# A change to a kernel

A Trainium2 kernel in raw Bass. Each change is traced through the code before it is run; then its result is given, and at the end why.

## The inputs

From the reference program:

~~~python
kernel_name = 'mk_gnn_ffn_d2_gnn_r32_28da9c'
~~~

The reference program's inputs, by name, type and shape:

~~~text
x: float32 [256, 512]
src: int32 [4352]
dst: int32 [4352]
edge_attr_128: float32 [4352, 128]
L0_gnn_W: float32 [512, 512]
L0_gnn_b: float32 [512]
L0_gnn_diffusion_weights: float32 [4]
L0_ffn_gw1: float32 [512, 256]
L0_ffn_gb1: float32 [256]
L0_ffn_gw2: float32 [256, 8]
L0_ffn_gb2: float32 [8]
L0_ffn_we1: float32 [8, 512, 1024]
L0_ffn_be1: float32 [8, 1024]
L0_ffn_we2: float32 [8, 1024, 512]
L0_ffn_be2: float32 [8, 512]
L1_gnn_W1: float32 [512, 640]
L1_gnn_b1: float32 [512]
L1_gnn_W2: float32 [512, 512]
L1_gnn_b2: float32 [512]
L1_gnn_W_ih: float32 [1536, 512]
L1_gnn_W_hh: float32 [1536, 512]
L1_gnn_b_ih: float32 [1536]
L1_gnn_b_hh: float32 [1536]
L1_gnn_gamma: float32 [512]
L1_gnn_beta: float32 [512]
L1_gnn_run_mean: float32 [512]
L1_gnn_run_var: float32 [512]
L1_ffn_router_w: float32 [512, 8]
L1_ffn_router_b: float32 [8]
L1_ffn_Wi: float32 [8, 512, 2048]
L1_ffn_Wh: float32 [8, 512, 2048]
L1_ffn_b: float32 [8, 2048]
L1_ffn_Wo: float32 [8, 512, 512]
L1_ffn_bo: float32 [8, 512]
~~~

## The kernel

This version passes the check below. Parts that the changes do not touch are left out, as marked.

~~~python
import numpy as np
import concourse.bass as bass
from concourse import mybir
from contextlib import ExitStack
P = 128
T = 256
NT = T // P
D = 512
KB = D // P
E = 8
MORE = 2 * T // (P + 1)
EDGES = 4352
ET = EDGES // P
C = 512
EPS = 1e-5
RAW = 4
SPL = 4
HOT0 = 16
GRP = 4
NG = -(-ET // GRP)
HOT1 = 5
GATH = 5
SUMS = 2
MSG = 3
EAHEAD = 3
EBANKS = 4
FFN_IN, FFN_OUT = 2, 2
LSTM_IN, LSTM_OUT = 3, 1
def moe_order(layer, n_in, n_out):
    order = []
    for step in range(E + 1):
        if step < E:
            order += [(layer, "in", step, c) for c in range(n_in)]
        if step >= 1:
            order += [(layer, "out", step - 1, c) for c in range(n_out)]
    return order
FFN_ORDER = moe_order("ffn", FFN_IN, FFN_OUT)
LSTM_ORDER = moe_order("lstm", LSTM_IN, LSTM_OUT)
EC = FFN_IN + FFN_OUT
GNN_ORDER = [("gnn", "W1")] + [("gnn", "Whh", g) for g in range(3)] + [("gnn", "W2")] \
    + [("gnn", "Wih", g) for g in range(3)]
ORDER = [("L0", "W")] + FFN_ORDER + GNN_ORDER + LSTM_ORDER
CHUNK = {key: n for n, key in enumerate(ORDER)}
def moe_store(layer, n_in):
    return [(layer, "in", e, c) if c < n_in else (layer, "out", e, c - n_in)
            for e in range(E) for c in range(EC)]
STORE = [("L0", "W")] + moe_store("ffn", FFN_IN) + GNN_ORDER + moe_store("lstm", LSTM_IN)
PLACE = {key: n for n, key in enumerate(STORE)}
def build(nc, A, out, node_rows):
    f32, f32r, bf16, i32, u32 = (mybir.dt.float32, mybir.dt.float32r, mybir.dt.bfloat16,
                                 mybir.dt.int32, mybir.dt.uint32)
    ALU = mybir.AluOpType
    ACT = mybir.ActivationFunctionType
    AX = mybir.AxisListType.X
    ctx = ExitStack()
    with ctx:
        def sb(name, shape, dt=f32, stack=ctx):
            return stack.enter_context(nc.sbuf_tensor(name, shape, dt))
        def sem(name):
            return ctx.enter_context(nc.semaphore(name))
# ... lines 61 to 79 left out
        iota_b = sb("iota_b", [P, T], bf16)
        more_i = [sb(f"more_i{i}", [P, 1 + MORE], i32) for i in range(2)]
        rw = sb("rw", [P, KB, E])
        gb = sb("gb", [P, 2, E])
        with ExitStack() as st:
            g0_src_f = sb("g0_src_f", [P, ET], f32, st)
            g0_S = sb("g0_S", [P, HOT0, T], bf16, st)
# ... lines 87 to 101 left out
        with ExitStack() as st:
# ... lines 103 to 111 left out
            G = sb("G", [P, 2, NT, P], f32r, st)
            GT = sb("GT", [P, 3, T], f32r, st)
# ... lines 114 to 137 left out
            rank = sb("rank", [P, E], f32, st)
            picked = sb("picked", [P, MORE, E], f32, st)
            prod = sb("prod", [P, 2 * NT, E], f32, st)
            ids = sb("ids", [P, 1 + MORE], f32, st)
            more_pc = sb("more_pc", [P, MORE, 2 * NT], f32, st)
            sel_m = sb("sel_m", [2 * E, 2, P], f32, st)
            sel_more = sb("sel_more", [2 * E, MORE, P], f32r, st)
            b_raw = sb("b_raw", [2 * E, 3 * C], f32, st)
            b_out = sb("b_out", [E, D], f32, st)
            gw1 = sb("gw1", [P, KB, 256], f32, st)
            gb1 = sb("gb1", [P, 2], f32, st)
            gw2 = sb("gw2", [P, 2, E], f32, st)
        with ExitStack() as st:
            g1_xT_hi = sb("g1_xT_hi", [P, NT, KB, P], f32r, st)
            g1_xT_lo = sb("g1_xT_lo", [P, NT, KB, P], f32r, st)
# ... lines 153 to 159 left out
            galpha = sb("galpha", [4, 1], f32, st)
            with ExitStack() as st2:
                ea = sb("ea", [P, 3, GRP * P], f32, st2)
                ea_hi = sb("ea_hi", [P, 2, GRP * P], f32r, st2)
# ... lines 164 to 167 left out
                m_lo = sb("m_lo", [P, MSG, D], f32r, st2)
            with ExitStack() as st2:
                pad = sb("pad0", [P, 7, GRP * P], f32, st2)
                gb_raw = sb("gb_raw", [4, 3 * D], f32, st2)
                g1_it = sb("g1_it", [4, 3, P], f32, st2)
                g1_t = sb("g1_t", [4, 3, P], f32, st2)
            with ExitStack() as st2:
                S1 = sb("S1", [P, NT, D], f32, st2)
                agg = sb("agg", [P, NT, D], f32, st2)
# ... lines 177 to 187 left out
        B = [ctx.enter_context(nc.psum_tensor(f"bank{i}", [P, C], f32)) for i in range(8)]
        def quarters(bank):
            return bank[:, :].rearrange("p (k t) -> p k t", k=KB)
        def diffusion_bank(step, n):
            return 2 + NT * (step % 2) + n
# ... lines 193 to 211 left out
            def __init__(self, eng, s):
                self.eng, self.s, self.n = eng, s, 0
            def __call__(self, ins):
                self.n += 1
                ins.then_inc(self.s, 1)
                self.eng.wait_ge(self.s, self.n)
        def both_tiles(eng, n, first_tile, value, chunk):
            if n == 0:
                eng.wait_ge(first_tile, value)
            else:
                eng.wait_ge(chunk_used, chunk + 1)
        class Run:
            def __init__(self, name, layer):
# ... lines 225 to 232 left out
                self.xe_cut = sem(f"{name}_xe_cut")
                self.gt_sb = sem(f"{name}_gt_sb")
                self.gates = sem(f"{name}_gates")
                self.h_ok = sem(f"{name}_h_ok")
# ... lines 237 to 247 left out
            def chunk(self, kind, e, c):
                if e >= E:
                    return self.end + EC * (e - E) + (c if kind == "in" else self.n_in + c)
                return self.base + self.at[(self.tag, kind, e, c)]
            def used(self, q):
                return (chunk_used, q + 1) if q < self.end else (self.more_used, q - self.end + 1)
            def lo(self, q):
                return (lo_cut, q + 1) if q < self.end else (self.more_lo, q - self.end + 1)
            def last_in(self, e):
                return self.chunk("in", e, self.n_in - 1)
            def last_out(self, e):
                return self.chunk("out", e, self.n_out - 1)
        ffn, lstm = Run("ffn", 0), Run("lstm", 1)
        gate = {n: sem(f"gate_{n}") for n in (
            "hid_ps", "hid_sb", "lg_ps", "shift", "exp", "d", "dexp", "mask", "pos_ps", "route",
            "combT", "more", "xn_cut", "par", "rows")}
        g0 = {n: sem(f"g0_{n}") for n in ("hot", "used", "cnt", "turn_ps", "adj", "h_ps",
                                          "cur", "cut", "lo", "ps", "xT_hi", "wh")}
# ... lines 266 to 276 left out
        def _(sp):
# ... lines 278 to 280 left out
            def load(n, former_cut, arrived, source):
                if former_cut:
                    sp.wait_ge(*former_cut)
                sp.dma_start(raw[n % RAW][:, :, :], source).then_inc(arrived, 16)
            def main(keys):
                for key in keys:
                    n = CHUNK[key]
                    load(n, (lo_cut, n - RAW + 1) if n >= RAW else None, raw_in[n % RAW],
                         weights[PLACE[key], :, :, :])
            def more(run):
                sp.wait_ge(gate["more"], run.layer + 1)
                table = more_i[run.layer]
                number = sp.value_load(table[0:1, 0:1], min_val=0, max_val=MORE)
                for job in range(MORE):
                    with sp.If(number > job):
                        expert = sp.value_load(table[0:1, 1 + job:2 + job], min_val=0, max_val=E - 1)
                        for c in range(EC):
                            q = EC * job + c
                            first = PLACE[(run.tag, "in", 0, 0)] + c
                            load(run.end + q, run.lo(run.end + q - RAW), run.more_in[q % RAW],
                                 weights[bass.ds(expert * EC + first, 1), :, :, :]
                                 .rearrange("a p k c -> (a p) k c"))
                for job in range(MORE):
                    with sp.If(number > job):
                        sp.wait_ge(run.more_lo, EC * (job + 1))
            def edge_attr(g):
                if g >= 3:
                    sp.wait_ge(g1["ea_hi"], g - 2)
                    sp.wait_ge(g1["ea_lo"], g - 2)
                n = min(GRP, ET - g * GRP) * P
                sp.dma_start(ea[:, g % 3, 0:n], A["ea"][:, g * GRP * P:g * GRP * P + n]).then_inc(ea_in[g % 3], 16)
            main([("L0", "W")] + FFN_ORDER)
            more(ffn)
            main(GNN_ORDER[0:4])
            sp.wait_ge(layer_done, 2)
# ... lines 316 to 320 left out
            main(LSTM_ORDER)
            more(lstm)
            sp.wait_ge(layer_done, 4)
            sp.dma_start(out.rearrange("(n p) d -> p n d", p=P), x[:, :, :]).then_inc(out_done, 16)
# ... lines 325 to 335 left out
            def root(layer):
                pool.wait_ge(var_ok, layer + 1)
                pool.tensor_tensor(rstd[:, :], var_eps[:, :], minus_half[:, :], ALU.pow).then_inc(rstd_ok, 1)
            root(0)
            bn_link = Chain(pool, pool_chain)
            def moe_params(b_in, b_o):
                n = b_in.shape[1]
                pool.dma_start(b_raw[0:E, 0:n], b_in).then_inc(par1, 16)
                pool.dma_start(b_raw[E:2 * E, 0:n], b_in).then_inc(par1, 16)
                pool.dma_start(b_out[:, :], b_o).then_inc(par1, 16)
# ... lines 346 to 374 left out
            def hot(t):
                if t >= HOT1:
                    pool.wait_ge(g1["sum_ps"], t - HOT1 + 1)
                pool.tensor_scalar(onehot[:, t % HOT1, :], iota_t[:, :], dst_f[:, t:t + 1], None,
                                   ALU.is_equal).then_inc(g1["hot_even"], 1)
# ... lines 380 to 398 left out
        def _(act):
            def cut_hi(n):
                act.wait_ge(raw_in[n % RAW], 16 * (n // RAW + 1))
                if n >= SPL:
                    act.wait_ge(chunk_used, n - SPL + 1)
                act.activation(whi[n % SPL][:, :, :], raw[n % RAW][:, :, :], ACT.Copy).then_inc(hi_cut, 1)
            def more_hi(run, q):
                act.wait_ge(run.more_in[(q - run.end) % RAW], 16 * ((q - run.end) // RAW + 1))
                act.wait_ge(*run.used(q - SPL))
                act.activation(whi[q % SPL][:, :, :], raw[q % RAW][:, :, :], ACT.Copy)\
                   .then_inc(run.more_hi, 1)
            done = [0]
            def cut_to(n):
                while done[0] < n:
                    cut_hi(done[0])
                    done[0] += 1
            def xT_copy(layer, dst):
                for n in range(NT):
                    act.wait_ge(xt_ps, NT * layer + n + 1)
                    act.activation(dst[:, n, :, :], quarters(B[5 - n]), ACT.Copy).then_inc(xt_sb, 1)
            def experts(run):
                def cuts(upto):
                    cut_to(min(upto, run.base + len(run.order)))
                def xe(e):
                    act.wait_ge(run.gather_ps, e + 1)
                    act.activation(xe_hi[:, :, :], quarters(B[6]), ACT.Copy).then_inc(run.xe_cut, 1)
                def outputs(e):
                    act.wait_ge(*run.used(run.last_out(e)))
                    act.wait_ge(run.gt_sb, e + 1)
                    act.activation(y_hi[:, :], B[7][:, :], ACT.Copy,
                                   scale=wslot[:, e % 3:e % 3 + 1]).then_inc(run.y_cut, 1)
                def turned(e):
                    for b in range(run.banks_h):
                        act.wait_ge(run.hT_ps, run.banks_h * e + b + 1)
                        act.activation(hT_hi[:, KB * b:KB * b + KB, :], quarters(B[5 - b]),
                                       ACT.Copy).then_inc(run.hT_hi, 1)
                def results(e):
                    if run.layer == 0:
                        for c in range(2):
                            act.wait_ge(*run.used(run.chunk("in", e, c)))
                            act.activation(act3[:, c, :], B[2 + c][:, :], ACT.Gelu).then_inc(run.h_ok, 1)
                        return
                    for c, f in ((0, ACT.Sigmoid), (1, ACT.Tanh), (2, ACT.Sigmoid)):
                        act.wait_ge(*run.used(run.chunk("in", e, c)))
                        act.activation(act3[:, c, :], B[2 + c][:, :], f).then_inc(run.gates, 1)
                        if e + 1 < E and c < 2:
                            cuts(run.chunk("in", e, c) + SPL + 1)
                    act.wait_ge(run.h_ok, 2 * e + 1)
                    act.activation(act3[:, 1, :], act3[:, 0, :], ACT.Tanh).then_inc(run.gates, 1)
                def more_cuts(first, upto):
                    for q in range(max(first, run.end), upto):
                        more_hi(run, q)
                cuts(run.base + SPL)
                xe(0)
                for step in range(E):
                    if step >= 2:
                        outputs(step - 2)
                    if step >= 1:
                        turned(step - 1)
                    if step >= 2:
                        cuts(run.last_out(step - 2) + SPL + 1)
                    results(step)
                    if step + 1 < E:
                        xe(step + 1)
                    cuts(run.last_in(step) + SPL + 1)
                act.wait_ge(gate["more"], run.layer + 1)
                number = act.value_load(more_i[run.layer][0:1, 0:1], min_val=0, max_val=MORE)
                outputs(E - 2)
                turned(E - 1)
                with act.If(number > 0):
                    more_cuts(run.end, run.last_out(E - 2) + SPL + 1)
                    xe(E)
                outputs(E - 1)
                for e in range(E, E + MORE):
                    with act.If(number > e - E):
                        more_cuts(run.last_out(E - 2) + SPL + 1 if e == E else run.chunk("out", e, 0),
                                  run.last_out(e) + 1)
                        results(e)
                    if e + 1 < E + MORE:
                        with act.If(number > e + 1 - E):
                            xe(e + 1)
                    with act.If(number > e - E):
                        turned(e)
                    if e + 1 < E + MORE:
                        with act.If(number > e + 1 - E):
                            more_cuts(run.chunk("in", e + 1, 0), run.last_in(e + 1) + 1)
                    with act.If(number > e - E):
                        outputs(e)
            cut_to(1)
            for n in range(NT):
                act.wait_ge(xt_ps, n + 1)
                act.activation(g0_xT_hi[:, n, :, :], quarters(B[5 - n]), ACT.Copy).then_inc(g0["xT_hi"], 1)
            cut_to(2)
            for i in range(3):
                for n in range(NT):
                    act.wait_ge(g0["cur"], NT * i + n + 1)
                    act.activation(g0_hi[:, n, :], g0_cur[:, n, :], ACT.Copy).then_inc(g0["cut"], 1)
                if i == 0:
                    for n in range(NT):
                        for j in range(3):
                            act.activation(g0_wh[:, j, n, :], g0_h[:, n, :], ACT.Copy,
                                           scale=g0_w[:, 2 - j:3 - j]).then_inc(g0["wh"], 1)
                    cut_to(4)
            act.wait_ge(g1["bn"], 1)
            act.activation(g2v[:, :], g2v[:, :], ACT.Sqrt).then_inc(g1["bn"], 1)
            def gating(nth):
                act.wait_ge(xn_ok, NT * (2 * nth - 1) + NT)
                xT_copy(2 * nth - 1, xnT)
                cut_to(SPL if nth == 1 else CHUNK[LSTM_ORDER[0]] + SPL)
                act.activation(xn_hi[:, :, :], xn[:, :, :], ACT.Copy).then_inc(gate["xn_cut"], 1)
                act.wait_ge(par1, PAR1[nth - 1])
                n = 2 * C if nth == 1 else 3 * C
                act.activation(b_hi[:, 0:n], b_raw[:, 0:n], ACT.Copy).then_inc(gate["xn_cut"], 1)
                if nth == 1:
                    for b in range(2):
                        act.wait_ge(gate["hid_ps"], b + 1)
                        act.activation(hid[:, b, :], B[2 + b][:, 0:T],
                                       ACT.Relu, bias=gb1[:, b:b + 1]).then_inc(gate["hid_sb"], 1)
                    act.wait_ge(gate["shift"], 1)
                    act.activation(pr[:, :, :], lg[:, :, :], ACT.Exp).then_inc(gate["exp"], 1)
                act.wait_ge(gate["d"], nth)
                act.activation(tw[:, :, 1], tw[:, :, 0], ACT.Exp).then_inc(gate["dexp"], 1)
            gating(1)
            experts(ffn)
            first = CHUNK[("gnn", "W1")]
            cut_to(first + 2)
            for n in range(NT):
                act.wait_ge(xt_ps, 2 * NT + n + 1)
                act.activation(g1_xT_hi[:, n, :, :], quarters(B[5 - n]), ACT.Copy).then_inc(xt_sb, 1)
            act.wait_ge(par2, 16 * 7)
            act.activation(w1e_hi[:, :], w1e[:, :], ACT.Copy).then_inc(g1["w1e_hi"], 1)
            cut_to(first + 3)
            act.wait_ge(par3, 16 * 4)
            act.activation(gb_rows[:, :], gb_raw[:, :], ACT.Copy).then_inc(g1["rows"], 1)
            cut_to(first + SPL)
            def ea_cut(g):
                n = min(GRP, ET - g * GRP) * P
                act.wait_ge(ea_in[g % 3], 16 * (g // 3 + 1))
                if g >= 2:
                    act.wait_ge(g1["e_ps"], GRP * (g - 1))
                act.activation(ea_hi[:, g % 2, 0:n], ea[:, g % 3, 0:n], ACT.Copy).then_inc(g1["ea_hi"], 1)
            ea_cut(0)
            ea_cut(1)
            def gh_copy(g, n):
                both_tiles(act, n, g1["gh_ps"], g + 1, CHUNK[("gnn", "Whh", g)])
                act.activation(gh[:, n, g, :], B[(6, 2, 4)[g] + n][:, :], ACT.Copy).then_inc(g1["gh_sb"], 1)
# ... lines 545 to 579 left out
        def _(dve):
            link = Chain(dve, dve_chain)
            def cut_lo(n):
                dve.wait_ge(hi_cut, n + 1)
                dve.tensor_tensor(wlo[n % SPL][:, :, :], raw[n % RAW][:, :, :],
                                  whi[n % SPL][:, :, :].bitcast(f32), ALU.subtract).then_inc(lo_cut, 1)
            def more_lo(run, q):
                dve.wait_ge(run.more_hi, q - run.end + 1)
                dve.tensor_tensor(wlo[q % SPL][:, :, :], raw[q % RAW][:, :, :],
                                  whi[q % SPL][:, :, :].bitcast(f32), ALU.subtract).then_inc(run.more_lo, 1)
            done = [0]
            def cut_to(n):
                while done[0] < n:
                    cut_lo(done[0])
                    done[0] += 1
            def layernorm(layer, meanwhile=None):
                for n in range(NT):
                    link(dve.bn_stats(stats[:, n, :], x[:, n, :]))
                for n in range(NT):
                    link(dve.bn_aggr(mv[:, n, :], stats[:, n, :]))
                dve.tensor_scalar(var_eps[:, :], mv[:, :, 1], EPS, None, ALU.add).then_inc(var_ok, 1)
                if meanwhile:
                    cut_to(meanwhile)
                dve.wait_ge(rstd_ok, layer + 1)
                for n in range(NT):
                    dve.tensor_scalar(xn[:, n, :], x[:, n, :], mv[:, n, 0:1], rstd[:, n:n + 1],
                                      ALU.subtract, ALU.mult).then_inc(xn_ok, 1)
# ... lines 607 to 622 left out
            def edge_hots(first, last):
                for t in range(first, last):
                    if t >= HOT0:
                        dve.wait_ge(g0["used"], t - HOT0 + 1)
                    dve.tensor_scalar(g0_S[:, t % HOT0, :], iota_b[:, :], g0_src_f[:, t:t + 1], None,
                                      ALU.is_equal)
                    dve.tensor_scalar(g0_D[:, t % HOT0, :], iota_b[:, :], dst_f[:, t:t + 1], None,
                                      ALU.is_equal).then_inc(g0["hot"], 1)
# ... lines 631 to 730 left out
            def bias_rows(nth):
                n = (2 if nth == 1 else 3) * C
                dve.wait_ge(gate["xn_cut"], 2 * nth)
                dve.scalar_tensor_tensor(out=b_rows[:, 0:n], in0=b_hi[:, 0:n].bitcast(f32),
                                         scalar=alpha[:, 0:1], in1=b_raw[:, 0:n],
                                         op0=ALU.mult, op1=ALU.add).then_inc(gate["rows"], 1)
            def more_experts(nth):
                dve.wait_ge(gate["route"], nth)
                link(dve.tensor_tensor_scan(rank[:, :], tri[:, P:P + E], over[:, :], 0.0, ALU.mult, ALU.add))
                for job in range(MORE):
                    link(dve.scalar_tensor_tensor(out=picked[:, job, :], in0=rank[:, :], scalar=job + 1.0,
                                                  in1=over[:, :], op0=ALU.is_equal, op1=ALU.mult))
                    link(dve.tensor_tensor(prod[:, 0, :], picked[:, job, :], iota_t[:, 0:E], ALU.mult))
                    link(dve.tensor_reduce(ids[:, 1 + job:2 + job], prod[:, 0, :], AX, ALU.add))
                link(dve.tensor_copy(ids[:, 0:1], rank[:, E - 1:E]))
                dve.tensor_copy(more_i[nth - 1][:, :], ids[:, :]).then_inc(gate["more"], 1)
                dve.wait_ge(gate["more"], nth)
            def experts(run):
                more_link = Chain(dve, more_chain[run.layer])
                def cuts(upto):
                    cut_to(min(upto, run.base + len(run.order)))
                def build_g(e):
                    if e >= 2:
                        dve.wait_ge(run.turn_ps, e - 1)
                    for n in range(NT):
                        slot = posm[:, n, e:e + 1] if e < E else more_pc[:, e - E, n:n + 1]
                        ins = dve.tensor_scalar(G[:, e % 2, n, :], iota_t[:, 0:P] if e < E else iota_t[:, P:T],
                                                slot, None, ALU.is_equal)
                    ins.then_inc(run.g_built, 1)
                def xe(e):
                    dve.wait_ge(run.xe_cut, 2 * e + 1)
                    dve.tensor_tensor(xe_lo[:, :, :], quarters(B[6]), xe_hi[:, :, :].bitcast(f32),
                                      ALU.subtract).then_inc(run.xe_cut, 1)
                    dve.wait_ge(run.turn_ps, e + 1)
                    dve.tensor_copy(GT[:, e % 3, :], B[5][:, 0:T])
                    dve.tensor_copy(wslot[:, e % 3:e % 3 + 1], B[5][:, T:T + 1]).then_inc(run.gt_sb, 1)
                def outputs(e):
                    dve.wait_ge(run.y_cut, 2 * e + 1)
                    dve.wait_ge(run.gt_sb, e + 1)
                    dve.scalar_tensor_tensor(out=y_lo[:, :], in0=B[7][:, :], scalar=wslot[:, e % 3:e % 3 + 1],
                                             in1=y_hi[:, :].bitcast(f32), op0=ALU.mult,
                                             op1=ALU.subtract).then_inc(run.y_cut, 1)
                def turned(e):
                    for b in range(run.banks_h):
                        dve.wait_ge(run.hT_hi, run.banks_h * e + b + 1)
                        dve.tensor_tensor(hT_lo[:, KB * b:KB * b + KB, :], quarters(B[5 - b]),
                                          hT_hi[:, KB * b:KB * b + KB, :].bitcast(f32),
                                          ALU.subtract).then_inc(run.hT_lo, 1)
                def results(e):
                    if run.layer == 1:
                        if e + 1 < E:
                            cuts(run.chunk("in", e, 0) + SPL + 1)
                        dve.wait_ge(run.gates, 4 * e + 2)
                        dve.tensor_tensor(act3[:, 0, :], act3[:, 0, :], act3[:, 1, :], ALU.mult)\
                           .then_inc(run.h_ok, 1)
                        if e + 1 < E:
                            cuts(run.chunk("in", e, 1) + SPL + 1)
                        dve.wait_ge(run.gates, 4 * e + 4)
                        dve.tensor_tensor(act3[:, 2, :], act3[:, 2, :], act3[:, 1, :], ALU.mult)\
                           .then_inc(run.h_ok, 1)
                def more_cuts(first, upto):
                    for q in range(max(first, run.end), upto):
                        more_lo(run, q)
                def prepare(e):
                    job = e - E
                    for n in range(NT):
                        for i, table in enumerate((posm, comb)):
                            ins = dve.tensor_tensor(prod[:, NT * i + n, :], table[:, n, :],
                                                    picked[:, job, :], ALU.mult)
                    more_link(ins)
                    more_link(dve.tensor_reduce(more_pc[:, job, :], prod[:, :, :], AX, ALU.add))
                    expert = ids[0:2 * E, 1 + job:2 + job]
                    dve.tensor_scalar(sel_m[:, 0, :], sel_v[:, 0, :], expert, None, ALU.is_equal)
                    more_link(dve.tensor_scalar(sel_m[:, 1, :], sel_v[:, 0, :], float(E), expert,
                                                ALU.subtract, ALU.is_equal))
                    more_link(dve.tensor_tensor(sel_more[:, job, :], sel_m[:, 0, :], sel_m[:, 1, :], ALU.max))
                    build_g(e)
                build_g(0)
                build_g(1)
                bias_rows(run.layer + 1)
                cuts(run.base + SPL)
                xe(0)
                more_experts(run.layer + 1)
                for step in range(E):
                    if step >= 2:
                        outputs(step - 2)
                    if step >= 1:
                        turned(step - 1)
                    if step >= 2:
                        cuts(run.last_out(step - 2) + SPL + 1)
                    results(step)
                    if step + 1 < E:
                        xe(step + 1)
                    if step + 2 < E:
                        build_g(step + 2)
                    if step == 0:
                        comb_turned(run.layer + 1)
                    cuts(run.last_in(step) + SPL + 1)
                    if run.layer == 0 and step == 3:
                        dve.wait_ge(g1["bn"], 2)
                        dve.reciprocal(g2v[:, :], g2v[:, :]).then_inc(g1["bn"], 1)
                number = dve.value_load(more_i[run.layer][0:1, 0:1], min_val=0, max_val=MORE)
                outputs(E - 2)
                turned(E - 1)
                with dve.If(number > 0):
                    prepare(E)
                    more_cuts(run.end, run.last_out(E - 2) + SPL + 1)
                    xe(E)
                outputs(E - 1)
                for e in range(E, E + MORE):
                    if e + 1 < E + MORE:
                        with dve.If(number > e + 1 - E):
                            prepare(e + 1)
                    with dve.If(number > e - E):
                        more_cuts(run.last_out(E - 2) + SPL + 1 if e == E else run.chunk("out", e, 0),
                                  run.last_out(e) + 1)
                        results(e)
                    if e + 1 < E + MORE:
                        with dve.If(number > e + 1 - E):
                            xe(e + 1)
                    with dve.If(number > e - E):
                        turned(e)
                    if e + 1 < E + MORE:
                        with dve.If(number > e + 1 - E):
                            more_cuts(run.chunk("in", e + 1, 0), run.last_in(e + 1) + 1)
                    with dve.If(number > e - E):
                        outputs(e)
                dve.wait_ge(run.sum_ps, E)
                for e in range(E, E + MORE):
                    with dve.If(number > e - E):
                        dve.wait_ge(run.sum_ps, e + 1)
                for n in range(NT):
                    link(dve.tensor_tensor(x[:, n, :], x[:, n, :], B[n][:, :], ALU.add))
            def comb_turned(nth):
                dve.wait_ge(gate["combT"], 2 * nth - 1)
                dve.tensor_copy(combT[:, :], B[7][0:E, 0:T]).then_inc(gate["combT"], 1)
            gating(1)
            experts(ffn)
            dve.drain().then_inc(layer_done, 1)
            layernorm(2)
            first = CHUNK[("gnn", "W1")]
            cut_to(first + 1)
            dve.wait_ge(xt_sb, 3 * NT)
            for n in range(NT):
                dve.tensor_tensor(g1_xT_lo[:, n, :, :], quarters(B[5 - n]),
                                  g1_xT_hi[:, n, :, :].bitcast(f32), ALU.subtract).then_inc(xt_sb, 1)
            cut_to(first + 2)
            dve.wait_ge(gate["par"], 2)
            link(dve.tensor_scalar(galpha[:, :], node_id[0:4, 0:1], 2.0, -1.0, ALU.is_ge, ALU.mult))
            for i, row in ((2, 0.0), (1, 1.0)):
                link(dve.tensor_scalar(g1_t[:, i, :], g1_it[:, i, :], row, None, ALU.is_equal))
                link(dve.scalar_tensor_tensor(out=gsel[:, i, :], in0=g1_it[:, i, :], scalar=row + 2.0,
                                              in1=g1_t[:, i, :], op0=ALU.is_equal, op1=ALU.max))
            dve.tensor_scalar(gsel[:, 0, :], g1_it[:, 0, :], 0.0, None, ALU.is_ge).then_inc(g1["gsel"], 1)
            dve.wait_ge(par2, 16 * 7)
            for n in range(NT):
                both_tiles(dve, n, g1["a_ps"], 1, CHUNK[("gnn", "W1")])
                dve.tensor_tensor(A_sb[:, n, :], B[2 + n][:, :], b1[:, :], ALU.add).then_inc(g1["a_sb"], 1)
            dve.wait_ge(g1["rows"], 1)
            dve.scalar_tensor_tensor(out=gb_rows[:, :], in0=gb_rows[:, :].bitcast(f32),
                                     scalar=galpha[:, 0:1], in1=gb_raw[:, :],
                                     op0=ALU.mult, op1=ALU.add).then_inc(g1["rows"], 1)
            cut_to(first + SPL)
            dve.wait_ge(g1["w1e_hi"], 1)
            dve.tensor_tensor(w1e_lo[:, :], w1e[:, :], w1e_hi[:, :].bitcast(f32), ALU.subtract)\
               .then_inc(g1["w1e_lo"], 1)
            def ea_cut(g):
                n = min(GRP, ET - g * GRP) * P
                dve.wait_ge(g1["ea_hi"], g + 1)
                dve.tensor_tensor(ea_lo[:, g % 2, 0:n], ea[:, g % 3, 0:n],
                                  ea_hi[:, g % 2, 0:n].bitcast(f32), ALU.subtract).then_inc(g1["ea_lo"], 1)
# ... lines 902 to 904 left out
            def m_cut(t):
                dve.wait_ge(g1["m_hi"], t + 1)
                dve.scalar_tensor_tensor(out=m_lo[:, t % MSG, :], in0=mp[:, t % SUMS, :], scalar=0.0,
                                         in1=m_hi[:, t % MSG, :].bitcast(f32), op0=ALU.max,
                                         op1=ALU.subtract).then_inc(g1["m_lo"], 1)
            def hot(t):
                if t >= HOT1:
                    dve.wait_ge(g1["sum_ps"], t - HOT1 + 1)
                dve.tensor_scalar(onehot[:, t % HOT1, :], iota_t[:, :], dst_f[:, t:t + 1], None,
                                  ALU.is_equal).then_inc(g1["hot_odd"], 1)
# ... lines 915 to 975 left out
        def _(pe):
            def mm3(ps, xh, xl, wh, wl, first, last):
                pe.matmul(ps, xh, wh, start=first, stop=False)
                pe.matmul(ps, xh, wl, start=False, stop=False)
                return pe.matmul(ps, xl, wh, start=False, stop=last)
            def has_chunk(n):
                pe.wait_ge(lo_cut, n + 1)
            def turn_x(layer):
                for n in range(NT):
                    pe.wait_ge(xn_ok, NT * layer + n + 1)
                    for k in range(KB):
                        ins = pe.transpose(quarters(B[5 - n])[:, k, :], xn[:, n, k * P:(k + 1) * P], ident)
                    ins.then_inc(xt_ps, 1)
            pe.wait_ge(consts_ok, 1)
            turn_x(0)
            pe.wait_ge(xt_sb, NT)
            has_chunk(0)
            for n in range(NT):
                for k in range(KB):
                    ins = mm3(B[2 + n][:, :], g0_xT_hi[:, n, k, :], g0_xT_lo[:, n, k, :],
                              whi[0][:, k, :], wlo[0][:, k, :], k == 0, k == KB - 1)
                ins.then_inc(g0["h_ps"] if n == 0 else chunk_used, 1)
            for t in range(ET):
                pe.wait_ge(g0["hot"], t + 1)
                for n in range(NT):
                    ins = pe.matmul(B[n][:, 0:T], g0_S[:, t % HOT0, n * P:(n + 1) * P], g0_D[:, t % HOT0, :],
                                    start=t == 0, stop=t == ET - 1)
                ins.then_inc(g0["used"], 1)
            pe.wait_ge(g0["cnt"], NT)
            for a in range(NT):
                for b in range(NT):
                    ins = pe.transpose(B[6][:, b * T + a * P:b * T + (a + 1) * P],
                                       g0_cnt[:, a, b * P:(b + 1) * P], ident)
            ins.then_inc(g0["turn_ps"], 1)
            for i in range(3):
                for m in range(NT):
                    if i == 0:
                        pe.wait_ge(g0["adj"], m + 1)
                    pe.wait_ge(g0["lo"], NT * i + m + 1)
                    for n in range(NT):
                        lhs = g0_adj[:, m, n * P:(n + 1) * P]
                        ps = B[diffusion_bank(i, n)]
                        pe.matmul(ps[:, :], lhs, g0_hi[:, m, :], start=m == 0, stop=False)
                        ins = pe.matmul(ps[:, :], lhs, g0_lo[:, m, :], start=False, stop=m == NT - 1)
                        if m == NT - 1:
                            ins.then_inc(g0["ps"], 1)
            def gating(nth):
                turn_x(2 * nth - 1)
                pe.wait_ge(par1, PAR1[0])
                pe.wait_ge(xt_sb, NT * 2 if nth == 1 else 5 * NT)
                if nth == 1:
                    for b in range(2):
                        for k in range(KB):
                            ins = pe.matmul(B[2 + b][:, 0:T].rearrange("p (n t) -> p n t", n=NT),
                                            gw1[:, k, b * P:(b + 1) * P], xnT[:, :, k, :],
                                            start=k == 0, stop=k == KB - 1)
                        ins.then_inc(gate["hid_ps"], 1)
                    pe.wait_ge(gate["hid_sb"], 2)
                for n in range(NT):
                    for k in range(2 if nth == 1 else KB):
                        lhs = hid[:, k, n * P:(n + 1) * P] if nth == 1 else xnT[:, n, k, :]
                        rhs = gw2[:, k, :] if nth == 1 else rw[:, k, :]
                        ins = pe.matmul(B[6][:, n * E:(n + 1) * E], lhs, rhs, start=k == 0,
                                        stop=k == (2 if nth == 1 else KB) - 1)
                ins.then_inc(gate["lg_ps"], 1)
                pe.wait_ge(gate["mask"], nth)
                pe.matmul(B[6][:, 32:32 + E], tri[:, 0:P], mask[:, 0, :], start=True, stop=True)
                pe.matmul(B[6][:, 32 + E:32 + 2 * E], tri[:, P:T], mask[:, 0, :], start=True, stop=False)
                pe.matmul(B[6][:, 32 + E:32 + 2 * E], tri[:, 0:P], mask[:, 1, :], start=False, stop=True)
                pe.matmul(B[6][:, 64:64 + E], tri[:, P:T], mask[:, 0, :], start=True, stop=False)
                pe.matmul(B[6][:, 64:64 + E], tri[:, P:T], mask[:, 1, :], start=False, stop=True)\
                  .then_inc(gate["pos_ps"], 1)
            def biases(nth):
                pe.wait_ge(gate["route"], nth)
                for n in range(NT):
                    ins = pe.matmul(B[7][0:E, n * P:(n + 1) * P], comb[:, n, :], ident, start=True, stop=True)
                ins.then_inc(gate["combT"], 1)
                pe.wait_ge(gate["combT"], 2 * nth)
                for n in range(NT):
                    pe.matmul(B[n][:, :], combT[:, n * P:(n + 1) * P], b_out[:, :], start=True, stop=False,
                              skip_group_check=True)
            def experts(run):
                def gather(e):
                    pe.wait_ge(run.g_built, e + 1)
                    if e >= 1:
                        pe.wait_ge(run.xe_cut, 2 * e)
                        pe.wait_ge(run.gt_sb, e)
                        if e >= 2:
                            pe.wait_ge(run.hT_lo, run.banks_h * (e - 1))
                    for k in range(KB):
                        for n in range(NT):
                            pe.matmul(quarters(B[6])[:, k, :], xn_hi[:, n, k * P:(k + 1) * P],
                                      G[:, e % 2, n, :], start=n == 0, stop=False)
                            ins = pe.matmul(quarters(B[6])[:, k, :], xn_lo[:, n, k * P:(k + 1) * P],
                                            G[:, e % 2, n, :], start=False, stop=n == NT - 1)
                    ins.then_inc(run.gather_ps, 1)
                    for n in range(NT):
                        pe.transpose(B[5][:, n * P:(n + 1) * P], G[:, e % 2, n, :].bitcast(f32), ident)
                    for n in range(NT):
                        weight = comb[:, n, e:e + 1] if e < E else more_pc[:, e - E, NT + n:NT + n + 1]
                        ins = pe.matmul(B[5][:, T:T + 1], G[:, e % 2, n, :].bitcast(f32),
                                        weight, start=n == 0, stop=n == NT - 1)
                    ins.then_inc(run.turn_ps, 1)
                def first_product(e):
                    if e == 0:
                        pe.wait_ge(gate["rows"], run.layer + 1)
                    pe.wait_ge(run.xe_cut, 2 * e + 2)
                    for c in range(run.n_in):
                        if e >= 1 and c == 0:
                            pe.wait_ge(run.h_ok, 2 * e)
                        q = run.chunk("in", e, c)
                        pe.wait_ge(*run.lo(q))
                        rows = sel[:, e, :] if e < E else sel_more[:, e - E, :]
                        pe.matmul(B[2 + c][:, :], rows, b_rows[:, c * C:(c + 1) * C],
                                  start=True, stop=False)
                        for k in range(KB):
                            ins = mm3(B[2 + c][:, :], xe_hi[:, k, :], xe_lo[:, k, :],
                                      whi[q % SPL][:, k, :], wlo[q % SPL][:, k, :], False, k == KB - 1)
                        ins.then_inc(run.used(q)[0], 1)
                def weighted_sum(e):
                    pe.wait_ge(run.y_cut, 2 * e + 2)
                    pe.wait_ge(run.gt_sb, e + 1)
                    for n in range(NT):
                        lhs = GT[:, e % 3, n * P:(n + 1) * P]
                        pe.matmul(B[n][:, :], lhs, y_hi[:, :], start=False, stop=False,
                                  skip_group_check=True)
                        ins = pe.matmul(B[n][:, :], lhs, y_lo[:, :], start=False,
                                        stop=e >= E - 1, skip_group_check=True)
                    ins.then_inc(run.sum_ps, 1)
                def second_product(e):
                    pe.wait_ge(run.hT_lo, run.banks_h * (e + 1))
                    if e >= 1:
                        pe.wait_ge(run.y_cut, 2 * e)
                    for c in range(run.n_out):
                        q = run.chunk("out", e, c)
                        pe.wait_ge(*run.lo(q))
                        for k in range(KB):
                            ins = mm3(B[7][:, :], hT_hi[:, c * KB + k, :], hT_lo[:, c * KB + k, :],
                                      whi[q % SPL][:, k, :], wlo[q % SPL][:, k, :],
                                      c == 0 and k == 0, c == run.n_out - 1 and k == KB - 1)
                        ins.then_inc(run.used(q)[0], 1)
                def turn_h(e, gathered):
                    pe.wait_ge(run.h_ok, 2 * (e + 1))
                    pe.wait_ge(run.gt_sb, gathered)
                    for b in range(run.banks_h):
                        for k in range(KB):
                            h = act3[:, b if run.layer == 0 else 2, k * P:(k + 1) * P]
                            ins = pe.transpose(quarters(B[5 - b])[:, k, :], h, ident)
                        ins.then_inc(run.hT_ps, 1)
                gather(0)
                for step in range(E):
                    first_product(step)
                    if step >= 2:
                        weighted_sum(step - 2)
                    if step + 1 < E:
                        gather(step + 1)
                    if step >= 1:
                        second_product(step - 1)
                    turn_h(step, min(step + 2, E))
                    if step == 0:
                        biases(run.layer + 1)
                pe.wait_ge(gate["more"], run.layer + 1)
                number = pe.value_load(more_i[run.layer][0:1, 0:1], min_val=0, max_val=MORE)
                weighted_sum(E - 2)
                with pe.If(number > 0):
                    gather(E)
                second_product(E - 1)
                with pe.If(number > 0):
                    first_product(E)
                weighted_sum(E - 1)
                for e in range(E, E + MORE):
                    if e + 1 < E + MORE:
                        with pe.If(number > e + 1 - E):
                            gather(e + 1)
                            pe.wait_ge(run.gt_sb, e + 2)
                    with pe.If(number > e - E):
                        turn_h(e, e + 1)
                        second_product(e)
                    if e + 1 < E + MORE:
                        with pe.If(number > e + 1 - E):
                            first_product(e + 1)
                    with pe.If(number > e - E):
                        weighted_sum(e)
            pe.wait_ge(layer_done, 1)
            gating(1)
            experts(ffn)
            pe.wait_ge(layer_done, 2)
            turn_x(2)
            q = CHUNK[("gnn", "W1")]
            pe.wait_ge(xt_sb, 4 * NT)
            has_chunk(q)
            for n in range(NT):
                for k in range(KB):
                    ins = mm3(B[2 + n][:, :], g1_xT_hi[:, n, k, :], g1_xT_lo[:, n, k, :],
                              whi[q % SPL][:, k, :], wlo[q % SPL][:, k, :], k == 0, k == KB - 1)
                ins.then_inc(g1["a_ps"] if n == 0 else chunk_used, 1)
            pe.wait_ge(g1["gsel"], 1)
            def whh(g, n):
                q = CHUNK[("gnn", "Whh", g)]
                has_chunk(q)
                ps = B[(6, 2, 4)[g] + n]
                if g == 1:
                    pe.wait_ge(g1["a_sb"], n + 1)
                for k in range(KB):
                    mm3(ps[:, :], g1_xT_hi[:, n, k, :], g1_xT_lo[:, n, k, :],
                        whi[q % SPL][:, k, :], wlo[q % SPL][:, k, :], k == 0, False)
                pe.wait_ge(g1["rows"], 2)
                ins = pe.matmul(ps[:, :], gsel[:, 0 if g < 2 else 1, :], gb_rows[:, g * D:(g + 1) * D],
                                start=False, stop=True)
                ins.then_inc(g1["gh_ps"] if n == 0 else chunk_used, 1)
            for g in range(2):
                for n in range(NT):
                    whh(g, n)
            pe.wait_ge(g1["w1e_lo"], 1)
            def edge_product(t):
                g, j = t // GRP, t % GRP
                if j == 0:
                    pe.wait_ge(g1["ea_lo"], g + 1)
                if t >= EBANKS:
                    pe.wait_ge(g1["mp"], t - EBANKS + 1)
                elif t == 0:
                    pe.wait_ge(g1["gh_sb"], 2 * NT)
                mm3(B[2 + t % EBANKS][:, :], ea_hi[:, g % 2, j * P:(j + 1) * P],
                    ea_lo[:, g % 2, j * P:(j + 1) * P], w1e_hi[:, :], w1e_lo[:, :], True, True)\
                    .then_inc(g1["e_ps"], 1)
            def edge_sum(t):
                pe.wait_ge(g1["m_lo"], t + 1)
                pe.wait_ge(g1["hot_odd"] if t % 2 else g1["hot_even"], t // 2 + 1)
                for n in range(NT):
                    lhs = onehot[:, t % HOT1, n * P:(n + 1) * P]
                    pe.matmul(B[n][:, :], lhs, m_hi[:, t % MSG, :], start=t == 0, stop=False)
                    ins = pe.matmul(B[n][:, :], lhs, m_lo[:, t % MSG, :], start=False, stop=t == ET - 1)
                ins.then_inc(g1["sum_ps"], 1)
# ... lines 1209 to 1250 left out
def kernel(**inputs):
# ... lines 1252 to 1257 left out
    def block(w, r, c):
        return w[r * C:(r + 1) * C, c * C:(c + 1) * C]
# ... lines 1260 to 1293 left out
    aps = {n[3:-5]: nc.dram_tensor(n, v.shape, _mybir.dt.from_np(v.dtype), kind="ExternalInput").ap()
           for n, v in arrays.items()}
    out = nc.dram_tensor("out_0_dram", (T, D), _mybir.dt.float32, kind="ExternalOutput").ap()
    node_rows = nc.dram_tensor("node_rows", (T, D), _mybir.dt.float32).ap()
# ... lines 1298 to 1301 left out
~~~

## The check

Each version is built for the chip and then run in the instruction-level simulator with its race detector on. The run must end, and the outputs must be finite and agree with the reference within bounds. A version can fail by a data race, a semaphore race, a deadlock, NaN or inf, wrong values, a read of memory that it has not written, or a refusal by the build. The simulator fills memory that was never written with NaN and refuses most reads of bytes that still belong to an earlier tile.

## Change 1, to the kernel above

~~~diff
--- before.py
+++ after.py
@@ -460,14 +460,16 @@
                     results(step)
                     if step + 1 < E:
                         xe(step + 1)
+                    else:
+                        act.wait_ge(gate["more"], run.layer + 1)
+                        number = act.value_load(more_i[run.layer][0:1, 0:1], min_val=0, max_val=MORE)
+                        with act.If(number > 0):
+                            xe(E)
                     cuts(run.last_in(step) + SPL + 1)
-                act.wait_ge(gate["more"], run.layer + 1)
-                number = act.value_load(more_i[run.layer][0:1, 0:1], min_val=0, max_val=MORE)
                 outputs(E - 2)
                 turned(E - 1)
                 with act.If(number > 0):
                     more_cuts(run.end, run.last_out(E - 2) + SPL + 1)
-                    xe(E)
                 outputs(E - 1)
                 for e in range(E, E + MORE):
                     with act.If(number > e - E):
@@ -810,7 +812,9 @@
                 bias_rows(run.layer + 1)
                 cuts(run.base + SPL)
                 xe(0)
+                comb_turned(run.layer + 1)
                 more_experts(run.layer + 1)
+                number = dve.value_load(more_i[run.layer][0:1, 0:1], min_val=0, max_val=MORE)
                 for step in range(E):
                     if step >= 2:
                         outputs(step - 2)
@@ -821,21 +825,22 @@
                     results(step)
                     if step + 1 < E:
                         xe(step + 1)
+                    else:
+                        with dve.If(number > 0):
+                            xe(E)
                     if step + 2 < E:
                         build_g(step + 2)
-                    if step == 0:
-                        comb_turned(run.layer + 1)
+                    elif step + 2 == E:
+                        with dve.If(number > 0):
+                            prepare(E)
                     cuts(run.last_in(step) + SPL + 1)
                     if run.layer == 0 and step == 3:
                         dve.wait_ge(g1["bn"], 2)
                         dve.reciprocal(g2v[:, :], g2v[:, :]).then_inc(g1["bn"], 1)
-                number = dve.value_load(more_i[run.layer][0:1, 0:1], min_val=0, max_val=MORE)
                 outputs(E - 2)
                 turned(E - 1)
                 with dve.If(number > 0):
-                    prepare(E)
                     more_cuts(run.end, run.last_out(E - 2) + SPL + 1)
-                    xe(E)
                 outputs(E - 1)
                 for e in range(E, E + MORE):
                     if e + 1 < E + MORE:
@@ -1045,11 +1050,12 @@
                 pe.matmul(B[6][:, 64:64 + E], tri[:, P:T], mask[:, 0, :], start=True, stop=False)
                 pe.matmul(B[6][:, 64:64 + E], tri[:, P:T], mask[:, 1, :], start=False, stop=True)\
                   .then_inc(gate["pos_ps"], 1)
-            def biases(nth):
+            def turn_comb(nth):
                 pe.wait_ge(gate["route"], nth)
                 for n in range(NT):
                     ins = pe.matmul(B[7][0:E, n * P:(n + 1) * P], comb[:, n, :], ident, start=True, stop=True)
                 ins.then_inc(gate["combT"], 1)
+            def biases(nth):
                 pe.wait_ge(gate["combT"], 2 * nth)
                 for n in range(NT):
                     pe.matmul(B[n][:, :], combT[:, n * P:(n + 1) * P], b_out[:, :], start=True, stop=False,
@@ -1123,22 +1129,27 @@
                             ins = pe.transpose(quarters(B[5 - b])[:, k, :], h, ident)
                         ins.then_inc(run.hT_ps, 1)
                 gather(0)
+                turn_comb(run.layer + 1)
                 for step in range(E):
                     first_product(step)
+                    if step == 0:
+                        biases(run.layer + 1)
                     if step >= 2:
                         weighted_sum(step - 2)
                     if step + 1 < E:
                         gather(step + 1)
+                    else:
+                        pe.wait_ge(gate["more"], run.layer + 1)
+                        number = pe.value_load(more_i[run.layer][0:1, 0:1], min_val=0, max_val=MORE)
+                        with pe.If(number > 0):
+                            gather(E)
                     if step >= 1:
                         second_product(step - 1)
+                    if step == E - 1:
+                        with pe.If(number > 0):
+                            pe.wait_ge(run.gt_sb, E + 1)
                     turn_h(step, min(step + 2, E))
-                    if step == 0:
-                        biases(run.layer + 1)
-                pe.wait_ge(gate["more"], run.layer + 1)
-                number = pe.value_load(more_i[run.layer][0:1, 0:1], min_val=0, max_val=MORE)
                 weighted_sum(E - 2)
-                with pe.If(number > 0):
-                    gather(E)
                 second_product(E - 1)
                 with pe.If(number > 0):
                     first_product(E)
~~~

### Trace

1. The diff, hunk by hunk.
   - ACT `experts`: at step 7 (E = 8) a new `else` waits `gate["more"]`, loads `number` and runs `xe(E)` under `If`. The later load and the later `xe(E)` go. It touches B[6], `xe_hi` and `xe_cut`.
   - DVE before the loop: `comb_turned` moves ahead of `more_experts` and the `number` load follows it. B[7], `combT`, `gate["combT"]`.
   - DVE loop: `prepare(E)` moves to step 6 and `xe(E)` to step 7. G slot 0, `more_pc`, `sel_more`, `prod`, GT slot 2, `wslot` column 2.
   - PE: `biases` is split. `turn_comb` runs after `gather(0)`, `biases` after `first_product(0)`. B[7], B[0], B[1].
   - PE loop: `gather(E)` moves to step 7 before `second_product(6)`, and a conditional `wait_ge(run.gt_sb, E + 1)` comes before `turn_h(7)`. B[5], B[6].

2. `comb` turn. PE order is now `gather(0)`, `turn_comb`, `first_product(0)`, `biases`. DVE order is `build_g(0)`, `build_g(1)`, `bias_rows`, `cuts`, `xe(0)`, `comb_turned`, `more_experts`. Can these two wait on each other? `turn_comb` needs `route` >= nth, an increment that lies in the gating left out. `more_experts` begins with `dve.wait_ge(gate["route"], nth)`, and nothing in `build_g`, `bias_rows`, `cuts`, `xe(0)` or `comb_turned` increments `route`, so no increment moved behind the new wait. For nth = 1, PE raises `combT` to 1, DVE waits for 1, copies and raises it to 2, and `biases` waits for 2. For nth = 2 the values are 3 and 4. `first_product(0)` needs `rows`, `xe_cut` 2 and the first `lo` chunks. All three DVE sources precede `comb_turned`, and none needs `biases`. There is no cycle.

3. Is B[7] free when `turn_comb` writes it earlier? In `experts` the only other writer is `second_product`, first at step 1, after `biases` on the same queue has waited for DVE's copy. The readers `outputs(e)` wait for `used(last_out(e))`, so they come later. Earlier phases (the `gh` banks of the GNN include 7) end before `layer_done` and the gating that `g_built` follows. `gather(0)` waits for `g_built` ahead of `turn_comb`. The move skips only `first_product(0)`, `gather(1)` and `turn_h(0)`, whose waits concern this layer.

4. `biases` earlier. It writes B[0] and B[1] with `start=True`. The first `weighted_sum(0)` comes at step 2, still behind it, so the has_written bits are set before the accumulating matmuls. First products use B[2] to B[4], hence no shared bank. `combT` is rewritten only in the second layer, far behind `layer_done`.

5. `prepare(8)` on DVE at step 6. The order there is `outputs(4)`, `turned(5)`, `cuts`, `results(6)`, `xe(7)`, `prepare(8)`. `step + 2 < E` is false at 6 and the `elif` holds; at 7 both are false, so it runs once. `number` was loaded after `more_experts` ended with `dve.wait_ge(gate["more"], nth)`. `picked` and `ids` are written through `link`, each with a wait. `prod` was last read in a linked reduction. `more_pc` is waited by `more_link` before `build_g(8)` takes `more_pc[:, 0, n:n+1]` as its scalar. `build_g(8)` writes G[:, 0] after `turn_ps >= 7`, so `gather(6)` has finished with that slot. `gather(7)` uses slot 1. `more_link` counts follow program order: job 0, then jobs 1 and 2 later.

6. `gather(8)` on PE at step 7, after `first_product(7)` and `weighted_sum(5)`. Its waits are `g_built >= 9` (DVE step 6), `xe_cut >= 16` (both halves of `xe(7)`), `gt_sb >= 8` and `hT_lo >= 7 * banks_h` (`turned(6)`). B[6] is overwritten only after ACT and DVE have read expert 7's gather. B[5] is overwritten only after DVE copied GT for 7 and subtracted hT for 6, which itself follows ACT's `hT_hi`. Both banks are covered.

7. Does step 7 deadlock? `turned(6)` on ACT and DVE precedes `xe(8)` in both lists and needs `turn_h(6)`, from PE step 6. Before it, `outputs(5)` needs `second_product(5)`, also step 6. `results(7)` on ACT needs `first_product(7)`, issued ahead of `gather(8)`. For the LSTM it also needs `h_ok` 15 from DVE; DVE's `results(7)` is likewise ahead of its `xe(8)`. ACT then meets gather_ps 9, and DVE meets `xe_cut` 17 and `turn_ps` 9. Nothing there depends on PE beyond `gather(8)`.

8. `second_product(6)` follows `gather(8)`; are its chunks cut before `xe(8)` could hold up the cutters? The cut at step 7 reaches `last_out(5) + 4`. In the FFN in-7 is +1 and +2, out-6 is +3 and +4. In the LSTM in-7 is +1 to +3 and out-6 is +4. All are included. The later `cuts(last_in(7) + SPL + 1)` covers out-7, first needed by `second_product(7)`, after the loop.

9. `xe(8)` storage. GT slot 8 % 3 = 2 and `wslot` column 2 belonged to expert 5. PE runs `weighted_sum(5)` before `gather(8)`, and DVE waits `turn_ps >= 9`. The Trainium skill states that matmuls start and complete in program order, so that wait covers the GT reads. ACT's `wslot` read in `outputs(5)` is covered by DVE's `y_cut >= 11`, and DVE's own read by `turn_ps >= 9`, since PE's `weighted_sum(5)` waits for `y_cut` 12 before `gather(8)`. Experts 6 and 7, still pending, use slots 0 and 1. `xe_hi` and `xe_lo` are rewritten after `gather_ps` 9 and `xe_cut` 17, both behind `first_product(7)`.

10. `turn_h(7)` writes B[5] (and B[4] in the FFN). Its old wait `min(9, 8)` is only `gt_sb >= 8`, which would leave DVE's copy of GT for expert 8 open. With `number > 0` the added wait requires 9, raised after both B[5] reads. With `number == 0` no gather for 8 took place and 8 is enough. DVE raises `gt_sb` to 9 in `xe(8)`, which needs nothing from `turn_h(7)`.

11. After the loop. ACT runs `outputs(6)`, `turned(7)`, `more_cuts`, `outputs(7)`. FFN `more_cuts` covers two chunks past the end, and the last needs `last_out(6)` used. The LSTM covers three with the same bound. `second_product(6)` ran in step 7. PE's `weighted_sum(6)`, `second_product(7)` and `first_product(8)` have their sources: `y_cut` 14 and 16, `hT_lo` for 7, `xe_cut` 18. `sel_more[:, 0]` was waited by `more_link` before `g_built` 9. `prepare(9)` later takes G slot 1 with `turn_ps >= 8`.

12. Names and conditions. `number` is assigned on PE and ACT in the `step == E - 1` branch and on DVE before the loop, always before its first `If`. `more_i[layer]` is read after `gate["more"]` on each engine. All three take the same branch from the same word, so conditional increments and waits match. No buffer is added.

13. The riskiest new access is the early `gather(8)` into B[5] beside `turn_h(6)` and `turn_h(7)`. `run.hT_lo` closes the first side and `pe.wait_ge(run.gt_sb, E + 1)` the second. GT slot 2 is closed by `weighted_sum(5)` standing before `gather(8)`. No fault was met, so the forecast is a pass, with some doubt left for Pool and gating lines left out.

Verdict before the run: it passes the check (chance of passing: 88 in 100).

### Result

The version passed the check.

## Why change 1 passed

A near version failed with a data race:

~~~text
PsumBankConflict: PSUM bank conflict (core 0): PE WRITE(bank5) and the earlier Activation READ(bank5) both use PSUM bank 5, partitions 0-31, and nothing orders them: the earlier instruction is Activation instruction #102 and engine PE is only synchronized with Activation instructions through #101.
Prior Instruction I-1026 : ACT Activation wait:S[ffn_hT_ps]>=15 out=[dt.float32r@hT_hi_set:[[1024, 128], [1, 512]]] in=[dt.float32@bank5_set:[[512, 128], [1, 512]], 0, 1, 0] func=ActivationFunctionType.Copy  update:S[ffn_hT_hi]++1
[cut]
~~~

From that version to this one (the hunks that bear on the fault; 2 others are left out):

~~~diff
--- before.py
+++ after.py
@@ -824,7 +826,10 @@
                     if step + 1 < E:
                         xe(step + 1)
+                    else:
+                        with dve.If(number > 0):
+                            xe(E)
                     if step + 2 < E:
                         build_g(step + 2)
-                    if step == E - 1:
+                    elif step + 2 == E:
                         with dve.If(number > 0):
                             prepare(E)
@@ -1135,12 +1139,16 @@
                     if step + 1 < E:
                         gather(step + 1)
+                    else:
+                        pe.wait_ge(gate["more"], run.layer + 1)
+                        number = pe.value_load(more_i[run.layer][0:1, 0:1], min_val=0, max_val=MORE)
+                        with pe.If(number > 0):
+                            gather(E)
                     if step >= 1:
                         second_product(step - 1)
+                    if step == E - 1:
+                        with pe.If(number > 0):
+                            pe.wait_ge(run.gt_sb, E + 1)
                     turn_h(step, min(step + 2, E))
-                pe.wait_ge(gate["more"], run.layer + 1)
-                number = pe.value_load(more_i[run.layer][0:1, 0:1], min_val=0, max_val=MORE)
                 weighted_sum(E - 2)
-                with pe.If(number > 0):
-                    gather(E)
                 second_product(E - 1)
                 with pe.If(number > 0):
~~~

The easiest place to break is B[5], which `turn_h` and the `G` transposes in `gather` share. `gather(8)` waits `run.hT_lo, run.banks_h * (e - 1)`, 14 in the FFN, which covers `turned(6)` only. In this version that is enough: `gather(8)` stands before `turn_h(7)`, so the last bank-5 turn is `turn_h(6)`. The added `pe.wait_ge(run.gt_sb, E + 1)` then holds `turn_h(7)` until DVE has read expert 8's result.

In the near version `gather(E)` ran after the loop, behind `turn_h(7)`, still waiting for 14. The message's Activation read waits `ffn_hT_ps>=15`, that is 2 * 7 + 0 + 1: `turned(7)`, first bank. The PE write is likely `gather(8)`'s transpose into B[5].

The kernel before the change had the same short wait. It was protected by `prepare(E)` standing after `turned(E - 1)` on DVE, so `g_built` 9 implied that both banks had been read. The near version moved `prepare(E)` to `step == E - 1`, ahead of `turned(7)`, and that cover went.

The rule comes from the message, and the Trainium skill's PSUM page agrees: accesses by two engines to one bank and quadrant must be ordered.

The trace in hindsight. The forecast was right, and by the right cause. Steps 6 and 10 decided it: `hT_lo` closes `turn_h(6)`, and `gt_sb` 9 closes `turn_h(7)`.

Step 11 is false in a detail: "`weighted_sum(6)`, `second_product(7)` and `first_product(8)` have their sources: `y_cut` 14 and 16". The first two wait for 14 and the third has no `y_cut` wait; 16 belongs to `weighted_sum(7)`.

The trace did not remark that `prepare(E)` after `turned(E - 1)` had been the old cover.

Step 2 rested in part on `route`, whose increment is in the gating left out. The pass settles that doubt and the Pool doubt for the simulated inputs only; chip behaviour is not run.

To carry over. When work that raises a semaphore, here `prepare` and `g_built`, is moved ahead of a bank read, check whether a consumer relied on that order. If so, one cure is to run the consumer before the bank's next use and let that use wait for its readers; another is to let the consumer wait for that read.
